# A change to a kernel

A Trainium2 kernel in raw Bass. Each change is traced through the code before it is run; then its result is given, and at the end why.

## The inputs

From the reference program:

~~~python
kernel_name = 'mk_adj_resnorm_d2_adj_256_531f40'
~~~

The reference program's inputs, by name, type and shape:

~~~text
x: float32 [8, 2048, 256]
adj: int32 [8, 2048, 2048]
L0_gnn_W: float32 [512, 256]
L0_gnn_b: float32 [256]
L1_gnn_W: float32 [256, 256]
L1_gnn_a1: float32 [32]
L1_gnn_a2: float32 [32]
L1_gnn_edge_emb: float32 [50, 8]
L1_gnn_ln_gamma: float32 [256]
L1_gnn_ln_beta: float32 [256]
~~~

## The kernel

This version passes the check below. Parts that the changes do not touch are left out, as marked.

~~~python
import numpy as np
import concourse.bass as bass
from concourse import mybir
from contextlib import ExitStack
F32 = mybir.dt.float32
BF16 = mybir.dt.bfloat16
I32 = mybir.dt.int32
ALU = mybir.AluOpType
ACT = mybir.ActivationFunctionType
AX = mybir.AxisListType.X
P = 128
B, N, C = 8, 2048, 256
H, DH = 8, 32
T = N // P
TILES = B * T
# ... lines 16 to 20 left out
CH = N // 8
# ... lines 22 to 24 left out
GROUPS = TILES // GROUP
# ... lines 26 to 30 left out
ROW = C + H
SENT = DEG + 1
MARK = 4096.0
# ... lines 34 to 38 left out
WIDEST = max(SLOTS)
FULL = 16
TOPS = 32
PACKED = P // TOPS
GATHERS = [FULL + (SLOTS[0] - FULL) // PACKED] + SLOTS[1:]
PAIRS = [(1, 2), (5, 7)]
HALF = P // 2
LATER = T + 7
AHEAD = T + 7
IDX_LEAD = (4, 2)
LAG0 = 9
LAG1 = 5
ROUNDS = TILES + LATER + 4
FLAGS_AT = TILES + 2
LAST = TILES - T
RING = 61
# ... lines 55 to 61 stand in the diff
def tile1(j):
    b, w = j // T, j % T
    return b, (w if b == B - 1 else ORDER1[w])
def ranked_in(r):
    n = r + AHEAD
    return n // GROUP if 0 <= n < TILES and n % GROUP == GROUP - 1 else None
def in_step(k):
    g, m = k // GROUP, k % GROUP
    if g == GROUP - 1:
        return T
    return GROUP * g + GROUP + m // 2
def out_ready(b):
    return b * T + T - 1 + LATER + 4 + 3
def order_perms():
    order, of_step, of_round = [], [], []
    ins = {}
    for k in range(T, TILES):
        ins.setdefault(in_step(k), []).append(("in", k))
    outs = [("out", k) for k in range((B - 1) * T)]
    for n in range(AHEAD + ROUNDS):
        start = len(order)
        order += ins.get(n, [])
        r = n - AHEAD
# ... lines 85 to 89 left out
PERMS, PERMS_OF_STEP, PERMS_OF = order_perms()
PERM_AT = {x: k for k, x in enumerate(PERMS)}
ROUND_OF = {PERMS[k]: r for r in range(ROUNDS) for k in PERMS_OF[r]}
def fins_in(r):
    return [k // GROUP for k in range(0, (B - 1) * T, GROUP) if ROUND_OF["out", k] == r + 1]
def place_tiles():
    at, order = 0, []
    where, before = {}, {}
    for r in range(TILES + LATER):
        for layer, i in ((0, r), (1, r - LATER)):
            if not 0 <= i < TILES:
# ... lines 101 to 128 left out
def build(nc, x, adj, w0, b0, w1, a1, a2, emb, gamma, beta, out):
    ctx = ExitStack()
    with ctx:
# ... lines 132 to 137 left out
        sorted_d = [nc.dram_tensor(f"sorted_d{b}", (N, SENT), F32).ap() for b in range(B)]
        nat_d = [nc.dram_tensor(f"nat_d{b}", (N, XROW), F32).ap() for b in range(B)]
        table_d = [nc.dram_tensor(f"table_d{b}", (N, ROW), F32).ap() for b in range(B)]
        fin_d = [nc.dram_tensor(f"fin_d{b}", (N, C), F32).ap() for b in range(B - 1)]
# ... lines 142 to 144 left out
        adj_i = [sb(f"adj_i{q}", [P, N], I32) for q in range(2)]
        adj_h = [sb(f"adj_h{q}", [P, N], BF16) for q in range(2)]
# ... lines 147 to 152 left out
        rank = sb("rank", [P, TILES])
# ... lines 154 to 158 left out
        own_in = sb("own_in", [P, TILES])
        fin = sb("fin", [P, GROUP * C])
        turned_out = [sb(f"turned_out{q}", [P, C]) for q in range(2)]
# ... lines 162 to 173 left out
        ring = sb("ring", [P, RING * ROW])
# ... lines 175 to 178 left out
        x1k = sb("x1k", [P, X1_KEPT * C])
# ... lines 180 to 193 left out
        res = [sb(f"res{q}", [P, C]) for q in range(4)]
# ... lines 195 to 203 left out
        a1_s = sb("a1_s", [P, DH])
        a2_s = sb("a2_s", [P, DH])
        gam = sb("gam", [P, C])
        bet = sb("bet", [P, C])
        ident = sb("ident", [P, P])
        ones = sb("ones", [P, P])
        ones_h = sb("ones_h", [P, P], BF16)
        below_h = sb("below_h", [P, P], BF16)
        c_i = sb("c_i", [P, 2 * DCODE + PAYS + 1 + B], I32)
        drev = sb("drev", [P, DCODE])
        kno = sb("kno", [P, DCODE])
        quad_i = sb("quad_i", [P, 1], I32)
        quad = sb("quad", [P, 1])
        slots_c = sb("slots_c", [P, T])
        least_c = sb("least_c", [P, T])
# ... lines 219 to 227 stand in the diff
        g_heat = ring[:, 0:N]
        g_mask = pay[:, 0:N]
        g_rows = ring[:, N:N + TOP * C]
        g_tab = ring[:, N + TOP * C:N + TOP * C + T * ROW]
        g_x1 = x1k[:, 0:T * C]
        g_value = x1k[:, T * C:T * C + N]
        g_heat_t = adj_i[1][:, :].bitcast(F32)
        g_top = sb("g_top", [P, WORDS])
        g_fill = sb("g_fill", [P, WORDS])
        g_idx = sb("g_idx", [P, WORDS], I32)
        g_deg = sb("g_deg", [P, T])
        g_lone = sb("g_lone", [P, 2])
        g_self = sb("g_self", [P, T * H])
        g_sums = sb("g_sums", [P, H])
        g_peak = sb("g_peak", [P, 1])
        score_p = [pb(f"score_p{h}", [P, N // 2]) for h in range(2)]
        turn_p = pb("turn_p", [P, 2 * C])
        lin_p = pb("lin_p", [P, 2 * C])
        code_p = score_p[0][:, :].bitcast(BF16)
        perm_p = score_p[1][:, 0:2 * C]
        pr = score_p[1][:, 2 * C:2 * C + WIDEST * H]
        count = score_p[1][:, 4 * C - P:4 * C]
        wh_p = pb("wh_p", [P, 2 * C])
        att_p = pb("att_p", [P, 2 * C])
        x1_p = att_p[:, C:2 * C]
        score_banks = [score_p[0][:, 0:512], score_p[0][:, 512:1024], score_p[1][:, 512:1024],
# ... lines 254 to 260 stand in the diff
        weights_done = sem("weights_done")
        adj_ld = [sem(f"adj_ld{q}") for q in range(2)]
        cast_done = sem("cast_done")
        cast_used = sem("cast_used")
        score_ready = sem("score_ready")
        score_used = sem("score_used")
        onehot_ready = sem("onehot_ready")
        tot_ready = sem("tot_ready")
        tot_copied = sem("tot_copied")
        rank_ready = sem("rank_ready")
        rank_used = sem("rank_used")
        place_put = sem("place_put")
        nat_st = [sem(f"nat_st{q}") for q in range(2)]
        pay_ld = [sem(f"pay_ld{q}") for q in range(2)]
        pick_ready = sem("pick_ready")
        permuted = sem("permuted")
# ... lines 277 to 304 left out
        logits_ready = sem("logits_ready")
        exp_ready = sem("exp_ready")
# ... lines 307 to 351 left out
        def need(eng, s, value):
            if value > 0:
                eng.wait_ge(s, value)
# ... lines 355 to 357 left out
        def ring_tile(layer, i):
# ... lines 359 to 361 left out
            return ring[:, at:at + SLOTS[u] * width]
        def x1_at(i):
            return x1k[:, i % X1_KEPT * C:(i % X1_KEPT + 1) * C]
# ... lines 365 to 376 left out
        def rank_at(g):
            return turn_p[:, 0:P] if GROUP * g + GROUP - 1 < AHEAD else lin_p[:, C:C + P]
        def first(i):
            return 0 <= i < TILES
        def pay_used(eng, g):
            if 0 <= g < GROUP:
                eng.wait_ge(scattered[g % 2], 16 * GROUP * (g // 2 + 1))
            elif g >= GROUP:
# ... lines 385 to 401 left out
        def _(sp):
            def load_adj(k):
                q = k % 2
                need(sp, cast_done, k - 1)
# ... lines 406 to 410 left out
            def store_perm(x):
# ... lines 412 to 417 left out
                else:
                    sp.dma_start(out_rows[k * P:(k + 1) * P, :], turned_out[k % 2][:, :]).then_inc(out_st[k % 2], 16)
            def store_final(j):
                b, u = tile1(j)
                sp.wait_ge(final_ready, j + 1)
                sp.dma_start(fin_d[b][u * P:(u + 1) * P, :], res[j % 4][:, :]).then_inc(final_out[j % 4], 16)
            def load_fin(k):
# ... lines 425 to 429 left out
                sp.dma_start(fin[:, :].rearrange("p (m c) -> p m c", c=C),
                             fin_d[b].rearrange("(m p g) c -> g p m c", p=P, g=GROUP)[g]).then_inc(fin_ld, 16)
            def load_idx(b, part):
# ... lines 433 to 437 left out
                need(sp, idx_ready, 2 * b + part)
# ... lines 439 to 453 left out
            def load_self(i):
                need(sp, z_ready, i - 3)
# ... lines 456 to 470 left out
            for n in range(AHEAD):
# ... lines 472 to 485 left out
            load_adj(AHEAD + 3)
            for r in range(ROUNDS):
                n = r + AHEAD
                if ranked_in(r - 1) is not None:
                    store_places(ranked_in(r - 1))
                for x in PERMS_OF[r - 1] if r else ():
# ... lines 492 to 499 left out
                if n + 4 < TILES:
# ... lines 501 to 513 left out
            def body(b):
                sp.sem_inc(g_go, 1)
                with sp.Fori(0, T) as t:
                    rows = bass.ds(b * N + t * P, P)
# ... lines 518 to 522 left out
                with sp.Fori(0, T) as t:
                    rows = bass.ds(b * N + t * P, P)
# ... lines 525 to 528 left out
                    sp.dma_start(out_rows[rows, :], res[0][:, :]).then_inc(g_dma, 16)
# ... lines 530 to 533 left out
        def _(pool):
            steps = 0
            def step(last):
                nonlocal steps
                steps += 1
                last.then_inc(consts_done, 1)
                pool.wait_ge(consts_done, steps)
            step(pool.memset(mark_h, 0.0))
            step(pool.memset(ones_h[:, :], 1.0))
            step(pool.affine_select(out=mark_h, in_=mark_h, compare_op=ALU.not_equal,
                                    fill=MARK, base=0, pattern=[[-1, P]], channel_multiplier=1))
            step(pool.iota(lead_i[0:1, :], pattern=[[-8, N // 8]], base=N, channel_multiplier=0))
            step(pool.iota(lead_i[32:33, 0:8], pattern=[[-1, 8]], base=0, channel_multiplier=0))
            assert steps == CONSTS0
            step(pool.memset(ident[:, :], 0.0))
            step(pool.memset(ones[:, :], 1.0))
            for u in range(T):
                step(pool.memset(slots_c[:, u:u + 1], float(SLOTS[u] if u else FULL)))
            step(pool.memset(slots_c[0:TOPS, 0:1], float(SLOTS[0])))
            for u in sum(PAIRS, ()):
                step(pool.memset(slots_c[HALF:P, u:u + 1], float(SLOTS[u] - 1)))
            step(pool.memset(least_c[:, :], 0.5))
            step(pool.memset(least_c[:, T - 1:T], -1.0))
            step(pool.memset(below_h[:, :], 1.0))
            step(pool.iota(c_i[:, 0:DCODE], pattern=[[-1, DCODE]], base=DCODE - 1, channel_multiplier=0))
            step(pool.iota(c_i[:, DCODE:2 * DCODE], pattern=[[1, DCODE]], base=0, channel_multiplier=0))
            step(pool.iota(c_i[:, 2 * DCODE:2 * DCODE + PAYS], pattern=[[0, 2], [P, GROUP]], base=0,
                           channel_multiplier=1))
            step(pool.iota(c_i[:, 2 * DCODE + PAYS:2 * DCODE + PAYS + 1], pattern=[[0, 1]], base=0,
                           channel_multiplier=1))
            step(pool.iota(c_i[:, 2 * DCODE + PAYS + 1:2 * DCODE + PAYS + 1 + B], pattern=[[N, B]], base=0,
                           channel_multiplier=0))
            step(pool.iota(count_i, pattern=[[1, P]], base=0, channel_multiplier=0))
            step(pool.affine_select(out=ident[:, :], in_=ident[:, :], compare_op=ALU.not_equal,
                                    fill=1.0, base=0, pattern=[[-1, P]], channel_multiplier=1))
            step(pool.tensor_copy(drev[:, :], c_i[:, 0:DCODE]))
            step(pool.tensor_copy(kno[:, :], c_i[:, DCODE:2 * DCODE]))
            step(pool.memset(kno[:, 0:1], -1.0))
            step(pool.tensor_copy(pay3[:, :, OWN], c_i[:, 2 * DCODE:2 * DCODE + PAYS]))
            step(pool.tensor_copy(graph_base[:, :], c_i[:, 2 * DCODE + PAYS + 1:2 * DCODE + PAYS + 1 + B]))
            step(pool.tensor_copy(count_f, count_i))
            step(pool.affine_select(out=below_h[:, :], in_=below_h[:, :], compare_op=ALU.is_gt,
                                    fill=0.0, base=0, pattern=[[1, P]], channel_multiplier=-1))
# ... lines 577 to 583 stand in the diff
                width = ROW if layer else XROW
                source = table_d[b] if layer else nat_d[b]
                need(pool, agg_ready, RING_FREE[layer, i][0])
                need(pool, att_ready, RING_FREE[layer, i][1])
                to = ring_tile(layer, i)
                if layer == 0:
                    if u % PART == 0:
                        pool.wait_ge(idx_ready, 2 * b + u // PART + 1)
                    if u == 0:
                        for q in range(2):
                            pool.wait_ge(nat_st[q], 16 * (GROUP // 2) * (b + 1))
                elif i % T == 0:
                    pool.wait_ge(idx_local, b + 1)
                    for q in range(4):
                        pool.wait_ge(tab_st[q], 16 * (T // 4) * (b + 1))
                pair = pair_of(layer, i)
# ... lines 600 to 613 left out
            def scatter_out(j):
                b, u = tile1(j)
                pool.wait_ge(final_ready, j + 1)
                pool.indirect_dma_start(
                    out=out_rows, out_offset=bass.IndirectOffsetOnAxis(ap=own_out[:, u:u + 1], axis=0),
                    in_=res[j % 4][:, :], in_offset=None, bounds_check=None).then_inc(last_out[j % 4], 16)
# ... lines 620 to 640 left out
            def body(b):
                take(pool, g_go)
                pool.iota(adj_i[1][:, :], pattern=[[-1, N]], base=int(MARK) + N, channel_multiplier=0)
                pool.drain()
                pool.tensor_copy(g_value, adj_i[1][:, :])
                pool.drain()
                pool.sem_inc(g_value_ready, 1)
                with pool.Fori(0, T) as t:
                    take(pool, g_idx_ready)
                    for k in range(TOP):
                        pool.indirect_dma_start(
                            out=g_rows[:, k * C:(k + 1) * C], out_offset=None, in_=x_rows,
                            in_offset=bass.IndirectOffsetOnAxis(ap=g_idx[:, k:k + 1], axis=0),
                            bounds_check=None).then_inc(g_gather, 16)
                    pool.reg_add(gathers, gathers, 16 * TOP)
                    pool.wait_ge(g_gather, gathers)
                    pool.sem_inc(g_rows_ready, 1)
            general(pool, body)
        @block.scalar
# ... lines 660 to 669 stand in the diff
            def totals(g):
                act.wait_ge(tot_ready, g + 1)
                act.activation(tot_s[:, :], rank_at(g)[:, 0:1], ACT.Copy).then_inc(tot_copied, 1)
            def copy_perm(x):
                kind, k = PERMS[x]
                act.wait_ge(permuted, x + 1)
                if kind == "in":
                    need(act, srt_out[k % 2], 16 * ((k - T) // 2))
                    act.activation(own_in[:, k:k + 1], perm_p[:, OWN:OWN + 1], ACT.Copy)
                    act.activation(srt[k % 2][:, :], perm_p[:, 0:SENT], ACT.Copy).then_inc(perm_copied, 1)
                else:
                    need(act, out_st[k % 2], 16 * (k // 2))
                    act.activation(turned_out[k % 2][:, :], perm_p[:, 0:C], ACT.Copy).then_inc(perm_copied, 1)
            def turn(i):
                act.wait_ge(turned, i + 1)
                need(act, lin_ready, i - 1)
                act.activation(h_t[i % 2][:, 0:C], turn_p[:, 0:C], ACT.Copy)
                act.activation(h_t[i % 2][:, C:2 * C], turn_p[:, C:2 * C], ACT.Relu).then_inc(h_ready, 1)
            def turn_x1(i):
                b, u = tile0(i)
                act.wait_ge(x1_turned, i + 1)
                need(act, wh_ready, i - 1)
# ... lines 692 to 695 left out
            def table(i):
                b, u = tile0(i)
                act.wait_ge(wh_ready, i + 1)
                need(act, tab_st[i % 4], 16 * (i // 4))
# ... lines 700 to 702 left out
            def mean(b):
                act.wait_ge(mean_summed, b + 1)
                act.activation(mean_wh[:, :], turn_p[:, 0:C], ACT.Copy, scale=1.0 / N)\
# ... lines 706 to 723 left out
            for n in range(AHEAD):
# ... lines 725 to 729 left out
            for r in range(ROUNDS - 1):
                j = r - LATER
                perms = list(PERMS_OF[r])
# ... lines 733 to 740 left out
                if first(r + AHEAD + 2):
                    cast(r + AHEAD + 2)
# ... lines 743 to 746 left out
                if perms:
                    copy_perm(perms[0])
# ... lines 749 to 755 left out
                if perms[1:]:
                    copy_perm(perms[1])
            def body(b):
# ... lines 759 to 773 left out
                act.activation(mean_wh[:, :], turn_p[:, 0:C], ACT.Copy, scale=1.0 / N)
# ... lines 775 to 781 left out
                        for g in range(4):
                            take(act, g_p_turned)
                            act.activation(g_heat_t[:, 512 * g:512 * (g + 1)], turn_p[:, :], ACT.Copy)
                            act.drain().then_inc(g_p_copied, 1)
                    take(act, g_var)
                    act.activation(std[:, 0:1], var[:, 0:1], ACT.Sqrt)
                    act.drain().then_inc(g_std, 1)
                    take(act, g_norm)
                    act.activation(neg[:, :], z2[:, :], ACT.Relu, scale=-1.0)
                    act.drain()
                    act.activation(neg[:, :], neg[:, :], ACT.Exp, scale=-1.0)
                    act.drain().then_inc(g_elu, 1)
                    take(act, g_var)
                    act.activation(std[:, 0:1], var[:, 0:1], ACT.Sqrt)
                    act.drain().then_inc(g_std, 1)
# ... lines 797 to 807 stand in the diff
            def ranks(g):
                pe.wait_ge(onehot_ready, g + 1)
                pe.matmul(rank_at(g)[:, 0:1], onehot[:, :], ones_h[:, 0:1], start=True, stop=True).then_inc(tot_ready, 1)
                pe.wait_ge(tot_copied, g + 1)
                pe.matmul(rank_at(g), tot_s[:, 0:1].broadcast_to([P, P]), below_h[:, :], start=True, stop=False)
                pe.matmul(rank_at(g), below_h[:, :], onehot[:, :], start=False, stop=True).then_inc(rank_ready, 1)
            def permute(x):
                kind, k = PERMS[x]
                pe.wait_ge(pick_ready, x + 1)
                need(pe, perm_copied, x)
                if kind == "in":
                    g = k // GROUP
                    pe.wait_ge(pay_ld[g % 2], 16 * (g // 2 + 1))
                    for t in range(GROUP):
                        last = pe.matmul(perm_p[:, 0:SENT], pick[x % 2][:, P * t:P * (t + 1)],
                                         pay3[:, GROUP * (g % 2) + t, :], start=(t == 0), stop=(t == GROUP - 1))
                else:
                    pe.wait_ge(fin_ld, 16 * (k // GROUP + 1))
                    for m in range(GROUP):
                        last = pe.matmul(perm_p[:, 0:C], pick[x % 2][:, P * m:P * (m + 1)],
                                         fin[:, C * m:C * (m + 1)], start=(m == 0), stop=(m == GROUP - 1))
                last.then_inc(permuted, 1)
            def turn(i):
                pe.wait_ge(agg_ready, i + 1)
                pe.wait_ge(xs_ld[i % 4], 16 * (i // 4 + 1))
                need(pe, h_ready, i)
# ... lines 834 to 839 left out
            def linear(i):
                pe.wait_ge(h_ready, i + 1)
                need(pe, z_ready, i)
# ... lines 843 to 849 left out
            def turn_x1(i):
                pe.wait_ge(x1_ready, i + 1)
                need(pe, x1t_ready, i)
# ... lines 853 to 856 left out
            def heads(i):
                pe.wait_ge(x1t_ready, i + 1)
                need(pe, tab_ready, i)
# ... lines 860 to 867 left out
                                     start=(c == 0), stop=(c == 1))
                last.then_inc(mean_summed, 1)
            def attend(j):
                u = tile1(j)[1]
                k = SLOTS[u]
                pe.wait_ge(weighted, j + 1)
                need(pe, att_copied, j)
                pe.wait_ge(x1t_ready, min(j + 1 + LATER - 3, TILES))
                rows = ring_tile(1, j)
                r3 = rows.rearrange("p (k c) -> p k c", c=ROW)
                for s in range(k):
                    on = P if u or s < FULL else TOPS
                    last = pe.matmul(att_p[:, 0:C], ident[0:on, :], r3[0:on, s, 0:C],
                                     start=(s == 0), stop=(s == k - 1))
                last.then_inc(att_ready, 1)
# ... lines 883 to 890 stand in the diff
                    need(pe, rank_used, n // GROUP)
# ... lines 892 to 898 stand in the diff
            for r in range(ROUNDS - 1):
                j = r - LATER
                perms = list(PERMS_OF[r])
                if first(j - 1):
                    attend(j - 1)
                if first(r - 3):
# ... lines 905 to 910 stand in the diff
                if first(r - 1):
                    linear(r - 1)
                if b is not None:
                    mean(b)
                if g is not None:
                    ranks(g)
                if first(r - 4):
                    heads(r - 4)
                if perms[1:]:
                    permute(perms[1])
                if b is not None:
# ... lines 922 to 927 stand in the diff
                        .then_inc(flag_summed, 1)
            def body(b):
                with pe.Fori(0, T) as t:
                    take(pe, g_agg)
                    for c in range(2):
                        pe.transpose(turn_p[:, P * c:P * (c + 1)], xs[0][:, P * c:P * (c + 1)], ident[:, :])
                    for c in range(2):
                        last = pe.transpose(turn_p[:, P * (c + 2):P * (c + 3)],
                                            agg[0][:, P * c:P * (c + 1)], ident[:, :])
                    last.then_inc(g_turned, 1)
                    take(pe, g_h)
                    pe.matmul(lin_p[:, 0:C], ones[0:1, :], b0_s[0:1, :], start=True, stop=False)
                    for c in range(4):
                        last = pe.matmul(lin_p[:, 0:C], h_t[0][:, P * c:P * (c + 1)], w0_s[:, c, :],
                                         start=False, stop=(c == 3))
# ... lines 943 to 957 left out
                with pe.Fori(0, T) as t:
                    for h in range(H):
                        take(pe, g_head)
                        for c in range(T):
                            last = pe.matmul(
                                score_p[c // 8][:, P * (c % 8):P * (c % 8 + 1)],
# ... lines 964 to 980 left out
        def _(dve):
            v = nc.vector
            def settle():
                v.drain()
# ... lines 985 to 1003 left out
                    v.max(put(r), src)
                    settle()
                    if r < rounds - 1:
                        v.match_replace(src, put(r), src, 0.0)
                        settle()
            def mark(n):
                dve.wait_ge(cast_done, n + 1)
                v.tensor_tensor(adj_h[n % 2][:, :], adj_h[n % 2][:, :], code_p, ALU.mult)
            def best(n, c):
                return pay3[:, n % PAYS, XROW + 8 * c:XROW + 8 * c + 8]
            def free_pay(n):
                if n % GROUP == 0:
                    pay_used(dve, n // GROUP - 2)
            def chunks(n):
                free_pay(n)
# ... lines 1019 to 1031 stand in the diff
            def degree_codes(g):
                settle()
                dve.wait_ge(cast_done, GROUP * g + GROUP)
                counts = pay3[:, GROUP * (g % 2):GROUP * (g % 2 + 1), DEG]
                v.tensor_scalar(degc[:, :], counts, float(DCODE - 1), None, ALU.min)
                settle()
                v.tensor_tensor(onehot[:, :].rearrange("p (d t) -> p d t", t=GROUP),
                                degc[:, :].unsqueeze(1).broadcast_to([P, DCODE, GROUP]),
                                drev[:, :].unsqueeze(2).broadcast_to([P, DCODE, GROUP]), ALU.is_equal)\
                    .then_inc(onehot_ready, 1)
            def rank_rows(g):
                settle()
                dve.wait_ge(rank_ready, g + 1)
                v.tensor_tensor(rprod[:, 0:P], rank_at(g), onehot[:, :], ALU.mult).then_inc(rank_used, 1)
                settle()
                mine = rank[:, GROUP * g:GROUP * (g + 1)]
                v.tensor_reduce(mine, rprod[:, 0:P].rearrange("p (d t) -> p t d", t=GROUP), AX, ALU.add)
                settle()
                need(dve, nat_st[g % 2], 16 * (g // 2))
# ... lines 1051 to 1055 left out
            def pick_rows(x):
                kind, k = PERMS[x]
                need(dve, permuted, x - 1)
                there = pick[x % 2][:, :].rearrange("p (t c) -> p t c", c=P)
                if kind == "in":
                    g, part = k // GROUP, k % GROUP
                    mine = rank[:, GROUP * g:GROUP * (g + 1)]
                else:
                    g, part = k // GROUP, k % GROUP
                    if g < GROUP:
                        dve.wait_ge(own_ld, 16)
                        own = own_first[:, :].rearrange("p (k c) -> p k c", c=SENT - OWN)[:, :, 0]
                    else:
                        dve.wait_ge(perm_copied, PERM_AT["in", GROUP * g + GROUP - 1] + 1)
                        own = own_in
                    mine = own[:, GROUP * g:GROUP * (g + 1)]
                v.scalar_tensor_tensor(there, count.unsqueeze(1).broadcast_to([P, GROUP, P]), float(P * part),
                                       mine.unsqueeze(2).broadcast_to([P, GROUP, P]),
                                       ALU.add, ALU.is_equal).then_inc(pick_ready, 1)
            def index_rows(b, part):
                q = b % 3
                at = part * PART
                wide = LISTED[part]
                raw = idx_raw[:, :].rearrange("p (u k) -> p u k", k=SENT - XROW)
                l3 = lst[:, 0:PART * wide].rearrange("p (u k) -> p u k", k=wide)
# ... lines 1081 to 1087 stand in the diff
                for x in range(max(rounds)):
                    for u in range(PART):
                        if x < rounds[u]:
                            v.max(l3[:, u, 8 * x:8 * x + 8], raw[:, u, 0:CAND])
                        elif x < wide // 8:
                            v.memset(l3[:, u, 8 * x:8 * x + 8], 0.0)
                    settle()
                    again = [u for u in range(PART) if x + 1 < rounds[u]]
                    for u in again:
                        v.match_replace(raw[:, u, 0:CAND], l3[:, u, 8 * x:8 * x + 8], raw[:, u, 0:CAND], 0.0)
                    if again:
                        settle()
                v.tensor_scalar(f3, l3, none, None, ALU.is_gt)
                v.tensor_copy(degf[q][:, at:at + PART], raw[:, :, DEG - XROW])
                if b == B - 1:
                    v.tensor_scalar(own_out[:, at:at + PART], raw[:, :, OWN - XROW], quad[:, 0:1], float(b * N),
                                    ALU.add, ALU.add)
                settle()
                v.tensor_reduce(found[:, at:at + PART], f3, AX, ALU.add)
                settle()
                v.tensor_tensor(bad[:, 2 * T + at:2 * T + at + PART], found[:, at:at + PART],
                                degf[q][:, at:at + PART], ALU.is_lt)
# ... lines 1110 to 1121 stand in the diff
                settle()
                v.tensor_scalar(i3, l3, float(N - 1), None, ALU.min)
                settle()
                if part == 0:
                    for z in range(PACKED):
                        word = idx_word(0, FULL + 2 * z)
                        v.tensor_copy(top[q][TOPS * z:TOPS * (z + 1), :], idx[q][0:TOPS, word:word + 2])
                    for c, pair in enumerate(PAIRS):
                        for z, u in enumerate(pair):
                            word = idx_word(u, SLOTS[u] - 1)
                            v.tensor_copy(pair_i[q][HALF * z:HALF * (z + 1), c:c + 1], idx[q][0:HALF, word:word + 1])
                v.drain().then_inc(idx_ready, 1)
            def index_places(i, rows):
                b, u = tile0(i)
                q, pair = b % 3, pair_of(0, i)
                places = rows.rearrange("p (k c) -> p c k", c=XROW)[:, PLACE, :]
# ... lines 1138 to 1163 left out
            def max_tile(i):
                b, u = tile0(i)
                a = agg[i % 2][:, :]
                need(dve, turned, i - 1)
# ... lines 1168 to 1171 left out
                if u == 0:
# ... lines 1173 to 1177 left out
                    last = v.tensor_tensor(a[0:TOPS, :], a[0:TOPS, :], rprod[0:TOPS, 0:C], ALU.max)
# ... lines 1179 to 1189 left out
                settle()
                dve.wait_ge(tab_ready, T * (b + 1))
                v.tensor_reduce(xmean[:, :], xsum[b % 2][:, :].rearrange("p (c t) -> p c t", t=T), AX, ALU.add)\
                    .then_inc(xsum_ready, 1)
                s3 = self_s[q][:, :].rearrange("p (u h) -> p u h", h=H)
                v.tensor_tensor(s3, s3, emb_s[:, :].unsqueeze(1).broadcast_to([P, T, H]), ALU.add)
                v.tensor_tensor(val[b % 2][:, :].rearrange("p (u k) -> p u k", k=WIDEST),
                                degf[q][:, :].unsqueeze(2).broadcast_to([P, T, WIDEST]),
                                kno[:, 0:WIDEST].unsqueeze(1).broadcast_to([P, T, WIDEST]), ALU.is_gt)
                settle()
            def steps(r):
                j, n = r - LATER, r + AHEAD
                i2, i3, j2, j3, j4 = r - 2, r - 3, j - 2, j - 3, j - 4
                if r:
                    dve.wait_ge(std_ready, r)
                    v.reciprocal(rstd[:, :], std[:, :])
# ... lines 1206 to 1217 stand in the diff
                if first(j3):
                    v.scalar_tensor_tensor(z2[:, :], z2[:, :], rstd[:, 1:2], bet[:, :],
                                           ALU.mult, ALU.add).then_inc(z2_ready, 1)
                if first(j4):
                    need(dve, final_out[j4 % 4], 16 * (min(j4, LAST) // 4))
                    need(dve, last_out[j4 % 4], 16 * ((j4 - LAST) // 4))
                    normal(res[j4 % 4][:, :], y2[:, :], 2).then_inc(final_ready, 1)
                if r == ROUNDS - 1:
                    return
                if first(j):
                    if j % T == 0:
                        graph_terms(j // T)
                    b, u = tile1(j)
                    k = SLOTS[u]
                    g3 = ring_tile(1, j).rearrange("p (k c) -> p k c", c=ROW)
                    ev = e[:, 0:k * H]
                    e3 = ev.rearrange("p (k h) -> p k h", h=H)
                settle()
                if first(j):
                    dve.wait_ge(rows_ld[1][j % 4], gathered(1, j))
                    own = self_s[b % 3][:, u * H:(u + 1) * H]
                    if u == 0:
                        unpack(ring_tile(1, j), ROW)
                        settle()
                        v.tensor_tensor(e3[0:TOPS, FULL:, :], g3[0:TOPS, FULL:, C:ROW], own[0:TOPS, :]
                                        .unsqueeze(1).broadcast_to([TOPS, k - FULL, H]), ALU.add)
                    if pair_of(1, j):
                        unpair(1, j, ring_tile(1, j), ROW)
                        settle()
                    w = k if u else FULL
                    v.tensor_tensor(e3[:, 0:w, :], g3[:, 0:w, C:ROW],
                                    own.unsqueeze(1).broadcast_to([P, w, H]), ALU.add)
                    settle()
                    v.scalar_tensor_tensor(ev, ev, 0.2, ev, ALU.mult, ALU.max)
                    settle()
                    v.tensor_reduce(mx[:, :], e3.rearrange("p k h -> p h k"), AX, ALU.max)
# ... lines 1254 to 1259 stand in the diff
                    b2, u2 = tile1(j2)
                    if u2 == T - 1:
                        q = b2 % 3
                        v.tensor_scalar(att, att, has[:, 2 * q:2 * q + 1], None, ALU.mult)
                        settle()
                        dve.wait_ge(mean_ready, b2 + 1)
                        v.scalar_tensor_tensor(att, mean_wh[:, :], has[:, 2 * q + 1:2 * q + 2], att,
                                               ALU.mult, ALU.add)
                if first(j3):
                    dve.wait_ge(elu_ready, j3 + 1)
                    v.scalar_tensor_tensor(y2[:, :], z2[:, :], 0.0, neg[:, :], ALU.max, ALU.add)
                if first(n) or first(j3) or first(j2):
                    settle()
                if ranked_in(r) is not None:
                    degree_codes(ranked_in(r))
                if first(i2):
                    dve.wait_ge(lin_ready, i2 + 1)
                    v.scalar_tensor_tensor(z0[:, :], lin_p[:, 0:C], 0.0, xs[i2 % 4][:, :],
                                           ALU.max, ALU.add).then_inc(z_ready, 1)
                if first(j2):
                    v.bn_stats(stats[:, 6:12], att)
                if first(j3):
                    b3, u3 = tile1(j3)
                    v.scalar_tensor_tensor(y2[:, :], y2[:, :], -1.0, x1_at(b3 * T + u3), ALU.add, ALU.add)
                settle()
                if first(i2):
# ... lines 1286 to 1292 stand in the diff
                    if first(there):
                        v.bn_aggr(mv[:, 2 * x:2 * x + 2], stats[:, 6 * x:6 * x + 6])
                if first(j):
                    p3 = pr[:, 0:k * H].rearrange("p (k h) -> p k h", h=H)
                    g4 = g3[:, :, 0:C].rearrange("p k (h d) -> p k h d", d=DH)
                    dve.wait_ge(exp_ready, j + 1)
                    v.tensor_tensor(p3, p3, val[b % 2][:, u * WIDEST:u * WIDEST + k].unsqueeze(2)
                                    .broadcast_to([P, k, H]), ALU.mult)
                settle()
                v.tensor_scalar(var[:, :], mv[:, :].rearrange("p (j k) -> p j k", k=2)[:, :, 1], EPS, None, ALU.add)\
                    .then_inc(var_ready, 1)
                if first(j):
                    v.tensor_reduce(su[:, :], p3.rearrange("p k h -> p h k"), AX, ALU.add)
                    settle()
                    v.reciprocal(su[:, :], su[:, :])
# ... lines 1308 to 1313 left out
                                        .broadcast_to([TOPS, k - FULL, H, DH]), ALU.mult)
                        settle()
                    v.tensor_tensor(g4[:, 0:w], g4[:, 0:w], p3[:, 0:w, :].unsqueeze(3)
                                    .broadcast_to([P, w, H, DH]), ALU.mult).then_inc(weighted, 1)
            v.memset(parts_h, 0.0)
            settle()
            dve.wait_ge(consts_done, CONSTS0)
            v.tensor_copy(parts_h[0:1, :].rearrange("p (q k) -> p q k", k=8),
                          lead_i[0:1, :].unsqueeze(2).broadcast_to([1, N // 8, 8]))
            v.tensor_copy(parts_h[32:33, :].rearrange("p (q k) -> p q k", k=8),
                          lead_i[32:33, 0:8].unsqueeze(1).broadcast_to([1, N // 8, 8]))
            v.drain().then_inc(parts_ready, 1)
            v.memset(mv[:, :], 1.0)
            v.memset(e[:, FULL * H:], FAR)
            for n in range(AHEAD):
# ... lines 1329 to 1335 stand in the diff
                    pick_rows(x)
                if n == GROUP - 1:
                    dve.wait_ge(consts_done, CONSTS1)
                    v.tensor_scalar(quad_i[:, :], c_i[:, 2 * DCODE + PAYS:2 * DCODE + PAYS + 1], GROUP - 1, None,
                                    ALU.bitwise_and)
                    settle()
# ... lines 1342 to 1358 stand in the diff
                if first(r):
                    if r % T == 0:
                        settle()
                        check_graph(r // T)
                    max_tile(r)
                steps(r)
                for part in range(2):
                    b = (r + IDX_LEAD[part]) // T
                    if (r + IDX_LEAD[part]) % T == 0 and 1 <= b < B:
                        index_rows(b, part)
                if r == FLAGS_AT:
                    v.drain().then_inc(flag_put, 1)
                if r == FLAGS_AT + 1:
                    dve.wait_ge(flag_summed, 1)
                    v.tensor_copy(flag_i[0:1, 0:B], turn_p[0:1, 0:B])
# ... lines 1374 to 1387 left out
            def body(b):
                take(dve, g_value_ready)
                with dve.Fori(0, T) as t:
# ... lines 1391 to 1398 left out
                    v.scalar_tensor_tensor(g_fill[:, :], g_top[:, :], MARK,
                                           g_top[:, 0:1].broadcast_to([P, WORDS]), ALU.is_le, ALU.mult)
                    settle()
                    v.scalar_tensor_tensor(g_top[:, :], g_top[:, :], MARK, g_top[:, :], ALU.is_gt, ALU.mult)
# ... lines 1403 to 1408 left out
                    v.tensor_scalar(g_top[:, :], g_top[:, :], -1.0, MARK + N, ALU.mult, ALU.add)
                    settle()
                    v.tensor_scalar(g_top[:, :], g_top[:, :], float(N - 1), None, ALU.min)
# ... lines 1412 to 1433 left out
                with dve.Fori(0, T) as t:
                    take(dve, g_adj)
                    v.tensor_scalar(g_mask, adj_i[0][:, :], -FAR, FAR, ALU.mult, ALU.add)
                    with dve.Fori(0, H) as h:
                        v.drain().then_inc(g_head, 1)
                        take(dve, g_row)
                        for g in range(2):
                            v.tensor_scalar(g_heat[:, 1024 * g:1024 * (g + 1)], score_p[g][:, :],
# ... lines 1442 to 1475 left out
                    normal(res[0][:, :], y2[:, :], 0)
# ... lines 1477 to 1481 left out
def kernel(**inputs):
# ... lines 1483 to 1493 left out
    out = nc.dram_tensor("out_dram", (B, N, C), _mybir.dt.float32, kind="ExternalOutput").ap()
# ... lines 1495 to 1497 left out
~~~

## The check

Each version is built for the chip and then run in the instruction-level simulator with its race detector on. The run must end, and the outputs must be finite and agree with the reference within bounds. A version can fail by a data race, a semaphore race, a deadlock, NaN or inf, wrong values, a read of memory that it has not written, or a refusal by the build. The simulator fills memory that was never written with NaN and refuses most reads of bytes that still belong to an earlier tile. The race detector takes semaphore waits and drains, with what follows from them, as order. Queue order serves between TensorE's matmuls and transposes, except in the row-tile case below; on another engine it does not order a compute instruction's write after an earlier compute instruction's read, whatever the distance. It also counts as data races, when nothing orders them, two engines on one PSUM bank and 32-partition quadrant, reads included; two matmuls from different row tiles of one tiling mode into one bank and quadrant; and two Pool instructions in which different Q7 cores both read or both write the same 16 partitions, the cores being counted from each operand's start partition. A wait on an engine's compute instruction covers its earlier compute instructions. Most reads of SBUF or PSUM bytes last written under another tensor's name are refused, padding included.

## Change 1, to the kernel above

~~~diff
--- before.py
+++ after.py
@@ -55,7 +55,7 @@
 X1_KEPT = 31
 CONSTS0 = 5
 CONSTS1 = 45
-CONSTS = 48
+CONSTS = 51
 ORDER1 = [6, 14, 11, 0, 2, 4, 13, 15, 1, 3, 5, 8, 10, 7, 9, 12]
 def tile0(i):
     return i // T, i % T
@@ -219,9 +219,9 @@
         graph_base = sb("graph_base", [P, B])
         cols_i = ring[:, 0:N].bitcast(I32)
         lead_i = ring[0:64, N:N + N // 8].bitcast(I32)
-        parts_h = ring[0:64, 2 * N:2 * N + N // 2].bitcast(BF16)
-        mark_h = ring[:, 3 * N:3 * N + P // 2].bitcast(BF16)
-        cols_h = x1k[:, 0:N // 2]
+        parts_h = fin[0:64, :].bitcast(BF16)
+        mark_h = turned_out[0][:, 0:P // 2].bitcast(BF16)
+        cols_h = [res[c][:, :] for c in range(4)]
         count_i = ring[:, 4 * N:4 * N + P].bitcast(I32)
         count_f = ring[:, 4 * N + P:4 * N + 2 * P]
         pay3 = pay[:, :].rearrange("p (t k) -> p t k", k=SENT)
@@ -254,7 +254,9 @@
                        lin_p[:, :], wh_p[:, :], att_p[:, :]]
         BANKS = len(score_banks)
         def score(n, c):
-            return score_banks[(4 * n + c) % BANKS]
+            return score_banks[(4 * n + c) % BANKS if n < T else c % 2]
+        def score_free(n, c):
+            return 4 * n + c - BANKS + 1 if n < T else 4 * T if n == T and c < 2 else 4 * n + c - 1
         weights_ld = sem("weights_ld")
         consts_done = sem("consts_done")
         parts_ready = sem("parts_ready")
@@ -577,7 +579,8 @@
             assert steps == CONSTS1
             step(pool.iota(cols_i, pattern=[[-1, N]], base=FIRST, channel_multiplier=0))
             step(pool.tensor_scalar(cols_i, cols_i, 65536.0, None, ALU.mult))
-            step(pool.tensor_copy(cols_h.bitcast(BF16), ring[:, 0:N]))
+            for c in range(4):
+                step(pool.tensor_copy(cols_h[c].bitcast(BF16), ring[:, 512 * c:512 * (c + 1)]))
             assert steps == CONSTS
             def gather(layer, i):
                 b, u = tile1(i) if layer else tile0(i)
@@ -660,10 +663,10 @@
         def _(act):
             def cast(n):
                 act.wait_ge(adj_ld[n % 2], 16 * (n // 2 + 1))
-                if n < T + 2:
+                if n < 2 * T + 2:
                     need(act, score_ready, 4 * (n - 1))
                 else:
-                    need(act, cast_used, n - 1 - T)
+                    need(act, cast_used, n - 1 - 2 * T)
                 pay_used(act, n // GROUP - 2)
                 act.activation(adj_h[n % 2][:, :], adj_i[n % 2][:, :], ACT.Copy,
                                accum_out=pay3[:, n % PAYS, DEG:DEG + 1]).then_inc(cast_done, 1)
@@ -797,11 +800,11 @@
             general(act, body)
         @block.tensor
         def _(pe):
-            def mark(n):
+            def mark(n, quarters=range(4)):
                 pe.wait_ge(cast_done, n + 1)
-                for c in range(4):
+                for c in quarters:
                     at = slice(512 * c, 512 * (c + 1))
-                    need(pe, score_used, 4 * n + c - BANKS + 1)
+                    need(pe, score_used, score_free(n, c))
                     pe.matmul(score(n, c), mark_h, adj_h[n % 2][:, at], start=True, stop=False)
                     pe.matmul(score(n, c), ones_h[0:64, :], parts_h[:, at], start=False, stop=True)\
                         .then_inc(score_ready, 1)
@@ -883,8 +886,7 @@
             pe.wait_ge(consts_done, CONSTS0)
             pe.wait_ge(parts_ready, 1)
             for n in range(AHEAD):
-                if n < T:
-                    mark(n)
+                mark(n)
                 if n == GROUP - 1:
                     pe.wait_ge(consts_done, CONSTS1)
                 if n % GROUP == GROUP - 1:
@@ -892,7 +894,7 @@
                     ranks(n // GROUP)
                 for x in PERMS_OF_STEP[n]:
                     permute(x)
-            pe.wait_ge(score_used, 4 * T)
+            mark(AHEAD, (0, 1))
             pe.wait_ge(weights_ld, 16 * 8)
             pe.wait_ge(weights_done, 1)
             pe.wait_ge(rank_used, AHEAD // GROUP)
@@ -905,6 +907,8 @@
                     turn_x1(r - 3)
                 if perms:
                     permute(perms[0])
+                if r + AHEAD < 2 * T:
+                    mark(r + AHEAD, (2, 3))
                 g, b = ranked_in(r), j // T if first(j) and j % T == 0 else None
                 if b is None and first(r):
                     turn(r)
@@ -922,6 +926,8 @@
                     pe.wait_ge(mean_ready, b + 1)
                     if first(r):
                         turn(r)
+                if r + AHEAD + 1 < 2 * T:
+                    mark(r + AHEAD + 1, (0, 1))
                 if r == FLAGS_AT:
                     pe.wait_ge(flag_put, 1)
                     pe.matmul(turn_p[0:1, 0:B], ones[:, 0:1], flag_in[:, :], start=True, stop=True)\
@@ -1019,13 +1025,10 @@
                 for c in range(8):
                     last = v.max(best(n, c), adj_h[n % 2][:, CH * c:CH * (c + 1)])
                 last.then_inc(cast_used, 1)
-            def search(n):
-                mark(n)
-                settle()
-                chunks(n)
-            def search_first(n):
-                free_pay(n)
-                for c in range(4):
+            def search_first(n, quarters=range(4)):
+                if quarters[0] == 0:
+                    free_pay(n)
+                for c in quarters:
                     dve.wait_ge(score_ready, 4 * n + c + 1)
                     v.max(best(n, 2 * c), score(n, c)[:, 0:CH])
                     v.max(best(n, 2 * c + 1), score(n, c)[:, CH:2 * CH]).then_inc(score_used, 1)
@@ -1081,7 +1084,7 @@
                 f3 = rprod[:, 0:PART * wide].rearrange("p (u k) -> p u k", k=wide)
                 b3 = rprod[:, 0:PART * wide].bitcast(I32).rearrange("p (u k) -> p u k", k=wide)
                 i3 = idx_part(b, part)
-                none = 0.0 if b else MARK
+                none = MARK if b < 2 else 0.0
                 rounds = [-(-SLOTS[at + u] // 8) for u in range(PART)]
                 settle()
                 dve.wait_ge(idx_ld, 16 * (2 * b + part + 1))
@@ -1110,12 +1113,12 @@
                 v.scalar_tensor_tensor(f3, l3, none, l3[:, :, 0:1].broadcast_to([P, PART, wide]),
                                        ALU.is_le, ALU.mult)
                 settle()
-                if b == 0:
+                if b < 2:
                     v.scalar_tensor_tensor(l3, l3, none, l3, ALU.is_gt, ALU.mult)
                     settle()
                 v.tensor_tensor(f3, l3, f3, ALU.add)
                 settle()
-                if b == 0:
+                if b < 2:
                     v.tensor_scalar(l3, f3, -1.0, MARK + N, ALU.mult, ALU.add)
                 else:
                     v.tensor_scalar(l3, b3, -1.0 / 65536, float(FIRST), ALU.mult, ALU.add)
@@ -1206,12 +1209,15 @@
                 if first(j3):
                     v.scalar_tensor_tensor(z2[:, :], att_s[j3 % 2][:, :], mv[:, 2:3], gam[:, :],
                                            ALU.subtract, ALU.mult)
-                if first(n):
+                if n < 2 * T:
+                    search_first(n, (0, 1))
+                elif first(n):
                     chunks(n)
                 if r and ranked_in(r - 1) is not None:
                     rank_rows(ranked_in(r - 1))
-                for x in PERMS_OF[r]:
-                    pick_rows(x)
+                perms = list(PERMS_OF[r])
+                if perms:
+                    pick_rows(perms[0])
                 settle()
                 if first(i3):
                     normal(x1_at(i3), z0[:, :], 0).then_inc(x1_ready, 1)
@@ -1254,6 +1260,8 @@
                     settle()
                     v.tensor_tensor(e3, e3, mx[:, :].unsqueeze(1).broadcast_to([P, k, H]), ALU.subtract)\
                         .then_inc(logits_ready, 1)
+                if perms[1:]:
+                    pick_rows(perms[1])
                 if first(j2):
                     dve.wait_ge(att_copied, j2 + 1)
                     att = att_s[j2 % 2][:, :]
@@ -1286,7 +1294,14 @@
                     v.bn_stats(stats[:, 0:6], z0[:, :])
                 if first(j3):
                     v.bn_stats(stats[:, 12:18], y2[:, :])
-                if first(n + 1):
+                if n < 2 * T:
+                    search_first(n, (2, 3))
+                if n + 1 == 2 * T:
+                    settle()
+                    for c in range(4):
+                        v.tensor_copy(score_p[0][:, C * c:C * (c + 1)], cols_h[c])
+                    settle()
+                if 2 * T <= n + 1 < TILES:
                     mark(n + 1)
                 settle()
                 for x, there in enumerate((i2, j2, j3)):
@@ -1329,7 +1344,6 @@
                 if n == T:
                     settle()
                     dve.wait_ge(consts_done, CONSTS)
-                    v.tensor_copy(score_p[0][:, :], cols_h)
                     v.tensor_copy(count, count_f)
                     settle()
                 for x in PERMS_OF_STEP[n]:
@@ -1342,17 +1356,13 @@
                     v.tensor_scalar(quad[:, :], quad_i[:, :], float(GN), None, ALU.mult)
                 if n % GROUP == GROUP - 1:
                     degree_codes(n // GROUP)
-                if n < T:
-                    search_first(n)
-                else:
-                    search(n)
+                search_first(n)
                 if n % GROUP == GROUP - 1:
                     rank_rows(n // GROUP)
                 if n in (T + 1, T + 2):
                     index_rows(0, n - T - 1)
                 if n == T + 2:
                     score_weights()
-            mark(AHEAD)
             settle()
             for r in range(ROUNDS):
                 j, n = r - LATER, r + AHEAD
~~~

### Trace

1. The hunks in order:
 - `CONSTS` goes from 48 to 51.
 - `parts_h` moves to `fin`, `mark_h` to `turned_out[0]`, and `cols_h` to the four `res` tensors.
 - `score` and `score_free` give tiles from T on the two banks of `score_p[0]`.
 - Pool copies the column codes in four pieces.
 - `cast` follows `score_ready` up to tile 2T+1.
 - PE `mark` takes quarters. The prologue marks all 23 tiles, then half of tile 23.
 - The PE rounds gain `mark(…, (2, 3))` and `mark(…, (0, 1))`.
 - DVE `search` goes and `search_first` takes quarters. `index_rows` treats b < 2 as PE-scored.
 - In `steps`, the loop over `pick_rows` splits: `perms[0]` stays, and `perms[1]` goes behind `logits_ready`.
 - The `code_p` copy moves to the round where n+1 == 2T. The prologue copy and `mark(AHEAD)` go.

2. Constants. `CONSTS1 = 45`, plus iota, tensor_scalar and four copies, is 51. The shapes also agree. `fin_d`'s rearrange needs m = GROUP with 128·GROUP·GROUP = 2048, so GROUP = 4. `fin[0:64, :]` is then 1024 fp32, or 2048 bf16, and each `res[c]` holds 512 bf16. The count closes.

3. Can the new homes be overwritten too early?
 - PE last reads `parts_h` and `mark_h` for tile 31: quarters 2 and 3 fall in r = 8, because 8+23 = 31.
 - `res` is first written by `normal` at j4 = 0, r = 27. `cols_h` is read at n+1 = 32, r = 8, on DVE with settles after it.
 - `fin` and `turned_out` serve outputs, which need finished tiles. The ACT copy waits `permuted`, a later PE instruction, which covers PE's earlier reads.
 - `fin` is filled from `fin_d`, whose data come from DVE after it waited `score_ready` for tile 31.
 
 Each is far from its next writer.

4. Are the first reads written? `mark_h`, `ones_h` and `lead_i` are built in the first five steps. DVE builds `parts_h` after `CONSTS0`, and PE waits `parts_ready`. DVE waits `CONSTS` at n == T, before r = 8 reads `res`. All are views of the same named tensors.

5. Bank reuse in scoring. There are six banks.
 - At n = 15, c = 3, the wait is 63-5 = 58: index 57 used the same bank six earlier.
 - At n = 16, c = 0, the wait is 64, so every first-graph bank is drained. For c = 2 it is 65, which frees index 64, the same bank `c % 2`.
 - At n = 31, c = 3, the wait is 126, freeing index 125.
 
 The removed `pe.wait_ge(score_used, 4 * T)` is implied by tile 16's wait of 64. The `code_p` write at r = 8 follows `score_ready` 128 and a settle. These close.

6. Can the interleaved marks deadlock? In round r = 0, n = 23:
 - PE issued quarters 0 and 1 before the loop.
 - PE marks quarters 2 and 3, needing `score_used` 93 and 94, which DVE's first search gives.
 - DVE's second search then frees 95 and 96 for `mark(24, (0, 1))` at the end of the PE round.
 - `cast(25)` needs `score_ready` 96, given by those PE quarters.
 
 At r = 8, tile 31 finishes and no tile 32 is marked on PE. `cast(34)` needs `cast_used` 1, which is `chunks(32)` in r = 9, and `adj_h[0]` is indeed tile 32's buffer. No cycle appears in printed lines.

7. Decoding. Tiles 16 to 31 carry PE-scored values, and `none = MARK if b < 2` with the b < 2 branches matches graph 1. `index_rows(1, …)` runs at r = 12 and 14, after tile 31.

8. The moved pick. `pick_rows` reads `count`, defined as `score_p[1][:, 4 * C - P:4 * C]`, columns 896 to 1023. `pr` is `score_p[1][:, 2 * C:…]`, from column 512. `score_p[1]` has 1024 fp32 columns, so columns 512 to 1023 are one 2 KiB bank holding both. Who else touches that bank? DVE first reads `p3` after `dve.wait_ge(exp_ready, j + 1)` and multiplies it in place, so ACT's exponential writes `pr`. Formerly every pick preceded the `logits_ready` increment, so that wait covered the read of `count`. Now the increment stands on `v.tensor_tensor(e3, e3, mx…)`, and `pick_rows(perms[1])` follows it. ACT may begin the Exp while DVE streams `count` over [P, 4, 128].

9. Does a round have both two permutations and a live j? `in_step(k)` is 4g+4+m//2, so two "in" tiles share a step: k = 44 and 45 give n = 48, r = 25, j = 2. `ins.get(n)` adds both in that round, so `perms[1:]` is not empty, and such pairs recur to k = 127 at r = 106. How `PERMS_OF` is cut is partly left out, but the `perms[1:]` branches on PE and ACT agree.

10. Could another ACT wait order Exp after the pick?
 - Exp must come before DVE's `var_ready` of the round, since DVE waits `exp_ready` first.
 - `copy_perm(perms[0])` waits only for the first pick, and `copy_perm(perms[1])` is the last entry of ACT's round, so it cannot guard the Exp.
 - PE's `linear(r-1)` waits `z_ready` of the same round, which follows the second pick. `table(r-4)`, through `heads`, would therefore impose order if it stood before the Exp.
 
 ACT's exact order there is left out; the logits handshake itself gives no order.

11. The Trainium skill's PSUM page says two different engines on one bank and 32-partition quadrant collide even at disjoint columns, with reads counted too. Both accesses cover all 128 partitions, so the quadrants are shared.

12. Weighing. Storage, scoring banks, semaphore counts and decoding close. The moved second pick leaves DVE reading `count` beside ACT's write of `pr` in the same bank, from about round 25. The likely first failure is a PSUM bank conflict reported as a data race; the remaining doubt is the unprinted position of Exp in ACT's round.

Verdict before the run: it fails with a data race (chance of passing: 17 in 100).

### Result

The version failed with a data race.

~~~text
PsumBankConflict: PSUM bank conflict (core 0): Activation WRITE(score_p1) and the earlier DVE READ(score_p1) both use PSUM bank 3, partitions 0-31, and nothing orders them: the earlier instruction is DVE instruction #919 and engine Activation is only synchronized with DVE instructions through #918.
Prior Instruction I-22885 : DVE TensorScalarPtr wait:S[permuted]>=28 out=[dt.float32@pick1_set:[[512, 128], [1, 512]]] in=[dt.float32@score_p1_set+896:[[1024, 128], [0, 4], [1, 128]], 128, dt.float32@rank_set+44:[[128, 128], [1, 4], [0, 128]]] op0=AluOpType.add reverse0=False op1=AluOpType.is_equal reverse1=False apply_transpose=False is_tensor_scalar_addr=False is_scalar_tensor_tensor=True is_tensor_tensor_scan=False negate_second_output=False  update:S[pick_ready]++1
Current Instruction I-10355 : ACT Activation wait:S[logits_ready]>=3 out=[dt.float32@score_p1_set+512:[[1024, 128], [1, 56]]] in=[dt.float32@e_set:[[192, 128], [1, 56]], 0, 1, 0] func=ActivationFunctionType.Exp  update:S[exp_ready]++1
~~~

## Trying a fix

Step 8 found this fault. DVE #919 is the moved `pick_rows(perms[1])`, reading `count` at `score_p1` +896; Activation's Exp writes `pr` at +512 in bank 3, and its `logits_ready` >= 3 covers DVE only through #918. Both picks must precede that increment again.

~~~diff
--- before.py
+++ after.py
@@ -1216,7 +1216,6 @@
                 if r and ranked_in(r - 1) is not None:
                     rank_rows(ranked_in(r - 1))
-                perms = list(PERMS_OF[r])
-                if perms:
-                    pick_rows(perms[0])
+                for x in PERMS_OF[r]:
+                    pick_rows(x)
                 settle()
                 if first(i3):
@@ -1261,6 +1260,4 @@
                     v.tensor_tensor(e3, e3, mx[:, :].unsqueeze(1).broadcast_to([P, k, H]), ALU.subtract)\
                         .then_inc(logits_ready, 1)
-                if perms[1:]:
-                    pick_rows(perms[1])
                 if first(j2):
                     dve.wait_ge(att_copied, j2 + 1)
~~~

Every read of `count` again comes before the round's `logits_ready`, and after the previous round's `exp_ready`, so Exp is ordered on both sides. The early second pick waits only for a permutation of an earlier PE round or of the prologue, whose new marks need no scores used later than that, so no cycle appears. Storage, banks and semaphore counts stay as changed. A later fault in graph 1's decoding or at the first output tiles could still show, but none is visible. Chance of passing: 88 in 100.

The patched version passed the check.

The run confirms that the reported conflict is gone and no other fault shows; the patched version was not run on a chip. The patch cures the fault by real order, giving up the second pick's later place. Just before the `e3` subtraction would also do. "Both picks must precede": a `pick_ready` wait ahead of Exp would order them too. "Every read of `count`": picks in the prologue and in rounds 0 to 23 have no previous round's `exp_ready`; no Exp writes `pr` before round 23, where j becomes 0. "Waits only for a permutation": an "out" pick also waits on `own_ld` or `perm_copied`, as it did before the change. That no cycle appears rests partly on ACT's round, whose order is partly left out; the run found no deadlock.

## Why change 1 failed

The deciding rule is in the message and in the Trainium skill's PSUM page: two engines on one bank and quadrant collide even at disjoint columns. Before the change, a wait on `logits_ready` covered both picks, because DVE issued them ahead of the increment. That page reports hardware errors and wrong data for such overlaps, so a run on a chip can end with an error and wrong data if the two overlap in time; this version was not run there.

The trace in hindsight. Steps 8, 9 and 11 decided it: the pick behind `logits_ready`, a live j in the round, and the shared bank. Step 9's first pair is confirmed by the message: `rank_set+44` is group 11, and the added scalar 128 is part 1, so k = 45. Step 9 leaned on the partly left-out construction of `PERMS_OF`; the reported pair supports it. Step 10's open doubt, whether another wait in ACT's left-out round order covers the pick, is settled by the message: none does. The patched version keeps the new banks, buffers, counts and decoding of steps 2 to 7 and passes, so those closures agree with the run.

To carry over. When an instruction that reads PSUM is moved past a semaphore increment, check which other engine that increment releases and whether it touches the same bank and quadrant, even at other columns under another view's name.
